# Projection split into two 64-row matmuls per node pair, with a two-bank PSUM target and node-strided evacuation

A Trainium2 kernel in raw Bass, reviewed for correctness before it was run.

## The reference

~~~python
import numpy as np
import jax
import jax.numpy as jnp
def _softmax(x, axis=-1):
    return jax.nn.softmax(x, axis=axis)
def _gelu(x):
    return jax.nn.gelu(x, approximate=True)
def _silu(x):
    return jax.nn.silu(x)
def _sigmoid(x):
    return jax.nn.sigmoid(x)
def _layernorm(x, axis=-1, eps=1e-5):
    m = jnp.mean(x, axis=axis, keepdims=True)
    v = jnp.var(x, axis=axis, keepdims=True)
    return (x - m) / jnp.sqrt(v + eps)
def _scatter_add(tgt, idx, src, axis=0):
    return tgt.at[idx].add(src)
def _segment_sum(src, seg, n):
    return jax.ops.segment_sum(src, seg, n)
kernel_name = 'mk_conv_seq_d1_conv_nhwc64_3f3014'
def setup_inputs(seed: int = 0):
    np.random.seed(seed)
    _w = jnp.asarray
    def _rec_inputs():
        import jax
        import jax.numpy as jnp
        _gk = jax.random.key(seed)
        x = -8.161e-05 + 0.9999 * jax.random.normal(jax.random.fold_in(_gk, 1), (8, 512, 207, 64), jnp.float32)
        return x
    x = _rec_inputs()
    def _L0_conv_setup():
        import jax, jax.numpy as jnp
        import numpy as np
        from jax import lax
        _DEC_LO = np.array([-0.010597401784997278, 0.032883011666982945, 0.030841381835986965, -0.18703481171888114, -0.02798376941698385, 0.6308807679295904, 0.7148465705525415, 0.23037781330885523], dtype=np.float32)
        _DEC_HI = np.array([-0.23037781330885523, 0.7148465705525415, -0.6308807679295904, -0.02798376941698385, 0.18703481171888114, 0.030841381835986965, -0.032883011666982945, -0.010597401784997278], dtype=np.float32)
        _L = 8
        _LEVEL = 3
        _ANA_K = jnp.asarray(np.stack([_DEC_LO[::-1].copy(), _DEC_HI[::-1].copy()]))[:, None, :]
        _SYN_K = jnp.asarray(np.stack([_DEC_LO, _DEC_HI]))[None, :, :]
        def _dwt(sig):
            out = lax.conv_general_dilated(sig[:, None, :], _ANA_K, (2,), [(_L - 2, _L - 1)], dimension_numbers=('NCH', 'OIH', 'NCH'))
            return (out[:, 0], out[:, 1])
        def _idwt(ca, cd):
            lhs = jnp.stack([ca, cd], axis=1)
            out = lax.conv_general_dilated(lhs, _SYN_K, (1,), [(1, 1)], lhs_dilation=(2,), dimension_numbers=('NCH', 'OIH', 'NCH'))
            return out[:, 0]
        key = jax.random.key(seed)
        ks = jax.random.split(key, 4)
        B, T, N, D = (8, 512, 207, 64)
        x = jax.random.normal(ks[0], (B, T, N, D), dtype=jnp.float32)
        component_weights = jax.random.normal(ks[1], (_LEVEL + 1, 1, 1, D, 1), dtype=jnp.float32) * 0.2
        proj_w = jax.random.normal(ks[2], (D, D), dtype=jnp.float32) * (1.0 / np.sqrt(D).astype(np.float32))
        proj_b = jax.random.normal(ks[3], (D,), dtype=jnp.float32) * 0.01
        return {'x': x, 'component_weights': component_weights, 'proj_w': proj_w, 'proj_b': proj_b}
    _L0_conv_all = _L0_conv_setup()
    _L0_conv_in = {k: v for k, v in _L0_conv_all.items() if k in ('component_weights', 'proj_w', 'proj_b', )}
    del _L0_conv_all
    return {
        "x": x,
        "L0_conv_component_weights": _L0_conv_in["component_weights"],
        "L0_conv_proj_w": _L0_conv_in["proj_w"],
        "L0_conv_proj_b": _L0_conv_in["proj_b"],
    }
def reference(x, L0_conv_component_weights, L0_conv_proj_w, L0_conv_proj_b):
    import jax
    import jax.numpy as jnp
    def _L0_conv_ref(x, component_weights, proj_w, proj_b):
        import jax, jax.numpy as jnp
        import numpy as np
        from jax import lax
        _DEC_LO = np.array([-0.010597401784997278, 0.032883011666982945, 0.030841381835986965, -0.18703481171888114, -0.02798376941698385, 0.6308807679295904, 0.7148465705525415, 0.23037781330885523], dtype=np.float32)
        _DEC_HI = np.array([-0.23037781330885523, 0.7148465705525415, -0.6308807679295904, -0.02798376941698385, 0.18703481171888114, 0.030841381835986965, -0.032883011666982945, -0.010597401784997278], dtype=np.float32)
        _L = 8
        _LEVEL = 3
        _ANA_K = jnp.asarray(np.stack([_DEC_LO[::-1].copy(), _DEC_HI[::-1].copy()]))[:, None, :]
        _SYN_K = jnp.asarray(np.stack([_DEC_LO, _DEC_HI]))[None, :, :]
        def _dwt(sig):
            out = lax.conv_general_dilated(sig[:, None, :], _ANA_K, (2,), [(_L - 2, _L - 1)], dimension_numbers=('NCH', 'OIH', 'NCH'))
            return (out[:, 0], out[:, 1])
        def _idwt(ca, cd):
            lhs = jnp.stack([ca, cd], axis=1)
            out = lax.conv_general_dilated(lhs, _SYN_K, (1,), [(1, 1)], lhs_dilation=(2,), dimension_numbers=('NCH', 'OIH', 'NCH'))
            return out[:, 0]
        B, T, N, D = x.shape
        sig = x.transpose(0, 2, 3, 1).reshape(-1, T)
        a = sig
        details = []
        for _ in range(_LEVEL):
            a, d = _dwt(a)
            details.append(d)
        coeffs = [a] + details[::-1]
        w = component_weights.reshape(_LEVEL + 1, D)
        enh = []
        for i, c in enumerate(coeffs):
            m = c.shape[-1]
            enh.append((c.reshape(-1, D, m) * w[i][None, :, None]).reshape(-1, m))
        rec = enh[0]
        for d in enh[1:]:
            rec = _idwt(rec[:, :d.shape[-1]], d)
        Tr = rec.shape[-1]
        if Tr > T:
            rec = rec[:, :T]
        elif Tr < T:
            rec = jnp.pad(rec, ((0, 0), (0, T - Tr)))
        xr = rec.reshape(B, N, D, T).transpose(0, 3, 1, 2)
        return x + xr @ proj_w.T + proj_b
    def _gn(v, G=32, eps=1e-5):
        B_, H_, W_, C_ = v.shape
        g = v.reshape(B_, H_, W_, G, C_ // G)
        m = jnp.mean(g, axis=(1, 2, 4), keepdims=True)
        s = jnp.var(g, axis=(1, 2, 4), keepdims=True)
        return ((g - m) / jnp.sqrt(s + eps)).reshape(v.shape)
    def _ln_c(v, eps=1e-6):
        m = jnp.mean(v, axis=-1, keepdims=True)
        s = jnp.var(v, axis=-1, keepdims=True)
        return (v - m) / jnp.sqrt(s + eps)
    def _ln_t(v, eps=1e-5):
        m = jnp.mean(v, axis=-1, keepdims=True)
        s = jnp.var(v, axis=-1, keepdims=True)
        return (v - m) / jnp.sqrt(s + eps)
    def _to_tokens(v):
        B_, H_, W_, C_ = v.shape
        return v.reshape(B_, H_ * W_, C_)
    def _from_tokens(t, like):
        return t.reshape(like.shape)
    x = _L0_conv_ref(x, L0_conv_component_weights, L0_conv_proj_w, L0_conv_proj_b)
    return x
_drawn_inputs = setup_inputs
def setup_inputs(seed=0):
    import zlib
    import numpy as np
    out = dict(_drawn_inputs(seed))
    spreads = {}
    factors = {'L0_conv_proj_b': 4.73}
    for name, (base, spread) in spreads.items():
        noise = np.random.default_rng([zlib.crc32(name.encode()), seed]).standard_normal(out[name].shape)
        drawn = base * np.exp(spread * noise) if base else spread * noise
        out[name] = jnp.asarray(drawn.astype(out[name].dtype))
    for name, factor in factors.items():
        out[name] = (out[name] * factor).astype(out[name].dtype)
    return out
~~~

## The kernel before

This version passed the check below.

~~~python
import concourse.bass as bass
from concourse import mybir
from contextlib import ExitStack
import numpy as np
BATCH, TIME, NODES, CHANNELS = 8, 512, 207, 64
LEVELS = 3
COMPONENTS = LEVELS + 1
PERIOD = 2 ** LEVELS
WINDOW = 13 * PERIOD
WINDOWS = -(-TIME // WINDOW)
FULL_WINDOWS = TIME // WINDOW
LAST = TIME - FULL_WINDOWS * WINDOW
STEP = WINDOW // PERIOD
CORE = [STEP, STEP, 2 * STEP, 4 * STEP]
HALO = [6, 6, 5, 3]
HALO_COLS = sum(HALO)
COLS = WINDOW + HALO_COLS
PART_WINDOWS = [3, 2]
PART_FIRST = [0, PART_WINDOWS[0]]
PART_COLS = [n * WINDOW + HALO_COLS for n in PART_WINDOWS]
ALL_COLS = sum(PART_COLS)
SEAM = PART_COLS[0] - HALO_COLS
SEAM_END = PART_COLS[0] + HALO_COLS
CHUNK_NODES = 9
CHUNKS = NODES // CHUNK_NODES
CHUNK = CHUNK_NODES * CHANNELS
UNIT = 2 * CHUNK
UNITS = BATCH * CHUNKS // 2
PAIRS = 3
PAIR = 2 * CHANNELS
GROUP = PAIRS * PAIR
GROUPS = UNIT // GROUP
SLOTS = 4
TURNS = UNITS // SLOTS
COEF_BUFS = 2 * PAIRS
DEC_LO = np.array([-0.010597401784997278, 0.032883011666982945, 0.030841381835986965, -0.18703481171888114,
                   -0.02798376941698385, 0.6308807679295904, 0.7148465705525415, 0.23037781330885523], np.float32)
DEC_HI = np.array([-0.23037781330885523, 0.7148465705525415, -0.6308807679295904, -0.02798376941698385,
                   0.18703481171888114, 0.030841381835986965, -0.032883011666982945, -0.010597401784997278],
                  np.float32)
def first_col(w):
    part = int(w >= PART_FIRST[1])
    return part * PART_COLS[0] + (w - PART_FIRST[part]) * WINDOW
def level_matrices(n):
    taps = len(DEC_LO)
    m = (n + 2 * taps - 3 - taps) // 2 + 1
    ana = np.zeros((2, m, n))
    syn = np.zeros((2, n, m))
    for f, h in enumerate((DEC_LO, DEC_HI)):
        for k in range(m):
            for j in range(taps):
                t = 2 * k + j - (taps - 2)
                if 0 <= t < n:
                    ana[f, k, t] = h[taps - 1 - j]
        for t in range(n):
            for j in range(taps):
                q = t + j - 1
                if q >= 0 and q % 2 == 0 and q // 2 < m:
                    syn[f, t, q // 2] = h[j]
    return ana, syn
def column_layout():
    cols = []
    for lo, hi in (([0] * 4, HALO), (HALO, CORE), (CORE, [c + h for c, h in zip(CORE, HALO)])):
        for i in range(COMPONENTS):
            cols += [(i, k) for k in range(lo[i], hi[i])]
    return cols
def window_matrices():
    n, to_parent, from_parent = TIME, np.eye(TIME), np.eye(TIME)
    analysis, synthesis = [], []
    for _ in range(LEVELS):
        ana, syn = level_matrices(n)
        analysis.insert(0, ana[1] @ to_parent)
        synthesis.insert(0, from_parent @ syn[1])
        to_parent, from_parent = ana[0] @ to_parent, from_parent @ syn[0]
        n = ana.shape[1]
    analysis.insert(0, to_parent)
    synthesis.insert(0, from_parent)
    t0 = WINDOW
    a = np.zeros((WINDOW, COLS), np.float32)
    s = np.zeros((COLS + 1, WINDOW), np.float32)
    for c, (i, k) in enumerate(column_layout()):
        a[:, c] = analysis[i][CORE[i] + k, t0:t0 + WINDOW]
        s[c, :] = synthesis[i][t0:t0 + WINDOW, CORE[i] + k]
    s[COLS, :] = 1.0
    return a, s
def wavelet_mix(nc, x, comp_w, w_t, bias, analysis_m, synthesis_m, out):
    fp32 = mybir.dt.float32
    fp32r = mybir.dt.float32r
    ALU = mybir.AluOpType
    ACT = mybir.ActivationFunctionType
    def full_windows(ap):
        return ap[:, 0:FULL_WINDOWS * WINDOW].rearrange(
            "b (w p) (c n) d -> b c p w (n d)", p=WINDOW, n=CHUNK_NODES)
    def last_window(ap):
        return ap[:, FULL_WINDOWS * WINDOW:TIME].rearrange("b p (c n) d -> b c p (n d)", n=CHUNK_NODES)
    x_full, x_last, out_full, out_last = full_windows(x), last_window(x), full_windows(out), last_window(out)
    with ExitStack() as ctx:
        def sb(name, shape, dtype=fp32):
            return ctx.enter_context(nc.sbuf_tensor(name, shape, dtype))
        def pb(name, shape):
            return ctx.enter_context(nc.psum_tensor(name, shape, fp32))
        def sem(name):
            return ctx.enter_context(nc.semaphore(name))
        x_sb = [sb(f"x_sb{s}", [WINDOW, WINDOWS, UNIT]) for s in range(SLOTS)]
        analysis_sb = sb("analysis_sb", [WINDOW, COLS])
        synthesis_sb = sb("synthesis_sb", [COLS + 1, WINDOW])
        synthesis_hi = sb("synthesis_hi", [COLS + 1, WINDOW], fp32r)
        synthesis_lo = sb("synthesis_lo", [COLS + 1, WINDOW], fp32r)
        w_sb = sb("w_sb", [PAIR, PAIR])
        comp_sb = sb("comp_sb", [PAIR, COMPONENTS])
        scale_sb = sb("scale_sb", [PAIR, ALL_COLS])
        bias_sb = sb("bias_sb", [COLS + 1, GROUP])
        seam_sb = [sb(f"seam_sb{i}", [PAIR, HALO_COLS]) for i in range(2)]
        coefs_sb = [sb(f"coefs_sb{i}", [PAIR, ALL_COLS]) for i in range(COEF_BUFS)]
        proj_hi = [sb(f"proj_hi{w}", [COLS + 1, GROUP], fp32r) for w in range(WINDOWS)]
        proj_lo = [sb(f"proj_lo{w}", [COLS + 1, GROUP], fp32r) for w in range(WINDOWS)]
        coefs_ps = [pb(f"coefs_ps{i}", [PAIR, 2, 512]) for i in range(2)]
        proj_ps = [pb(f"proj_ps{i}", [128, 512]) for i in range(2)]
        synth_ps = [pb(f"synth_ps{i}", [128, 512]) for i in range(2)]
        cleared = sem("cleared")
        analysis_loaded = sem("analysis_loaded")
        comp_loaded = sem("comp_loaded")
        w_loaded = sem("w_loaded")
        consts_loaded = sem("consts_loaded")
        scale_built = sem("scale_built")
        hi_built = sem("hi_built")
        lo_built = sem("lo_built")
        loaded = [[sem(f"loaded{s}_{half}") for half in range(2)] for s in range(SLOTS)]
        stored = [sem(f"stored{s}") for s in range(SLOTS)]
        analysed = sem("analysed")
        seam_added = sem("seam_added")
        scaled = sem("scaled")
        projected = sem("projected")
        hi_copied = sem("hi_copied")
        lo_copied = sem("lo_copied")
        synthesised = sem("synthesised")
        summed = sem("summed")
        CONSTS_LOADED = 16 * 2
        UNIT_DMAS = 4
        GROUPS_PER_TURN = SLOTS * GROUPS
        def rows(w):
            return WINDOW if w < FULL_WINDOWS else LAST
        block = ctx.enter_context(nc.Block())
        @block.sync
        def _(sp):
            def chunk_views(turn, s, half, full, last):
                chunk = turn * (2 * SLOTS) + 2 * s + half
                b, c = chunk // CHUNKS, chunk % CHUNKS
                cols = slice(half * CHUNK, (half + 1) * CHUNK)
                return ((full[b, c], x_sb[s][:, 0:FULL_WINDOWS, cols]),
                        (last[b, c], x_sb[s][0:LAST, FULL_WINDOWS, cols]))
            def load_unit(turn, s):
                for half in range(2):
                    for dram, slot in chunk_views(turn, s, half, x_full, x_last):
                        sp.dma_start(slot, dram).then_inc(loaded[s][half], 16)
            def store_chunk(turn, s, half):
                for dram, slot in chunk_views(turn, s, half, out_full, out_last):
                    sp.dma_start(dram, slot).then_inc(stored[s], 16)
            load_unit(0, 0)
            sp.wait_ge(consts_loaded, CONSTS_LOADED)
            for s in range(1, SLOTS - 1):
                load_unit(0, s)
            def turn_of(turn, first=False, last=False):
                for s in range(SLOTS):
                    for half in range(2):
                        groups = -(-(half + 1) * CHUNK // GROUP)
                        sp.wait_ge(summed, turn * (GROUPS_PER_TURN * WINDOWS) + (s * GROUPS + groups) * WINDOWS)
                        store_chunk(turn, s, half)
                    if s == 0:
                        if not first:
                            sp.wait_ge(stored[SLOTS - 1], turn * (16 * UNIT_DMAS))
                        load_unit(turn, SLOTS - 1)
                    elif not last:
                        sp.wait_ge(stored[s - 1], turn * (16 * UNIT_DMAS) + 16 * UNIT_DMAS)
                        load_unit(turn + 1, s - 1)
            turn_of(0, first=True)
            with sp.Fori(1, TURNS - 1) as turn:
                turn_of(turn)
            turn_of(TURNS - 1, last=True)
            for s in range(SLOTS):
                sp.wait_ge(stored[s], TURNS * 16 * UNIT_DMAS)
        @block.gpsimd
        def _(pool):
            pool.wait_ge(comp_loaded, 2 * 16)
            for part in range(2):
                at = part * PART_COLS[0]
                for lo, hi, reps in (([0] * COMPONENTS, HALO, PART_WINDOWS[part] + 1),
                                     (HALO, CORE, PART_WINDOWS[part])):
                    for i in range(COMPONENTS):
                        n = hi[i] - lo[i]
                        for r in range(reps):
                            c = r * WINDOW + at
                            last = nc.gpsimd.tensor_copy(scale_sb[:, c:c + n],
                                                         comp_sb[:, i:i + 1].to_broadcast([PAIR, n]))
                        at += n
            last.then_inc(scale_built, 1)
        @block.tensor
        def _(pe):
            pe.wait_ge(analysis_loaded, 16)
            def analyse(turn, s, g, p, first):
                done = (turn * GROUPS_PER_TURN + s * GROUPS + g) * PAIRS + p
                local = (s * GROUPS + g) * PAIRS + p
                if p == 0 and g < 2:
                    pe.wait_ge(loaded[s][g], turn * (8 * UNIT_DMAS) + 8 * UNIT_DMAS)
                if not (first and local < 2):
                    pe.wait_ge(scaled, done - 1)
                col = g * GROUP + p * PAIR
                for w in range(WINDOWS):
                    part = int(w >= PART_FIRST[1])
                    at = first_col(w) - part * PART_COLS[0]
                    mm = nc.tensor.matmul(coefs_ps[local % 2][:, part, at:at + COLS],
                                          x_sb[s][0:rows(w), w, col:col + PAIR], analysis_sb[0:rows(w), :],
                                          start=w == PART_FIRST[part],
                                          stop=w == PART_FIRST[part] + PART_WINDOWS[part] - 1,
                                          skip_group_check=True)
                mm.then_inc(analysed, 1)
            def project(turn, s, g, w, first):
                done = turn * GROUPS_PER_TURN + s * GROUPS + g
                local = (s * GROUPS + g) * WINDOWS + w
                if not (first and local < 2):
                    pe.wait_ge(lo_copied, done * WINDOWS + (w - 1))
                for p in range(PAIRS):
                    if w == 0:
                        pe.wait_ge(scaled, done * PAIRS + p + 1)
                    coefs = coefs_sb[((s * GROUPS + g) * PAIRS + p) % COEF_BUFS]
                    at = first_col(w)
                    mm = nc.tensor.matmul(proj_ps[local % 2][0:COLS, p * PAIR:(p + 1) * PAIR],
                                          coefs[:, at:at + COLS], w_sb[:, :], start=True, stop=True)
                mm.then_inc(projected, 1)
            def synthesise(turn, s, g, w, first):
                done = turn * GROUPS_PER_TURN + s * GROUPS + g
                local = (s * GROUPS + g) * WINDOWS + w
                pe.wait_ge(lo_copied, done * WINDOWS + (w + 1))
                if not (first and local < 2):
                    pe.wait_ge(summed, done * WINDOWS + (w - 1))
                rec = synth_ps[local % 2][0:rows(w), 0:GROUP]
                nc.tensor.matmul(rec, synthesis_lo[:, 0:rows(w)], proj_hi[w][:, :], start=True, stop=False)
                nc.tensor.matmul(rec, synthesis_hi[:, 0:rows(w)], proj_lo[w][:, :], start=False, stop=False)
                nc.tensor.matmul(rec, synthesis_hi[:, 0:rows(w)], proj_hi[w][:, :], start=False,
                                 stop=True).then_inc(synthesised, 1)
            def turn_of(turn, first=False, last=False):
                for s in range(SLOTS):
                    for g in range(GROUPS):
                        def analyse_ahead(p):
                            if g + 1 < GROUPS:
                                analyse(turn, s, g + 1, p, first)
                            elif s + 1 < SLOTS:
                                analyse(turn, s + 1, 0, p, first)
                            elif not last:
                                analyse(turn + 1, 0, 0, p, False)
                        def synthesise_behind(w):
                            if g > 0:
                                synthesise(turn, s, g - 1, w, first)
                            elif s > 0:
                                synthesise(turn, s - 1, GROUPS - 1, w, first)
                            elif not first:
                                synthesise(turn - 1, SLOTS - 1, GROUPS - 1, w, False)
                        project(turn, s, g, 0, first)
                        analyse_ahead(0)
                        synthesise_behind(3)
                        project(turn, s, g, 1, first)
                        synthesise_behind(4)
                        analyse_ahead(1)
                        project(turn, s, g, 2, first)
                        synthesise(turn, s, g, 0, first)
                        project(turn, s, g, 3, first)
                        analyse_ahead(2)
                        synthesise(turn, s, g, 1, first)
                        project(turn, s, g, 4, first)
                        synthesise(turn, s, g, 2, first)
            for p in range(PAIRS):
                analyse(0, 0, 0, p, True)
            pe.wait_ge(w_loaded, 2 * 16)
            pe.wait_ge(lo_built, 2)
            turn_of(0, first=True)
            with pe.Fori(1, TURNS - 1) as turn:
                turn_of(turn)
            turn_of(TURNS - 1, last=True)
            for w in (3, 4):
                synthesise(TURNS - 1, SLOTS - 1, GROUPS - 1, w, False)
        @block.scalar
        def _(act):
            halves = [slice(side * CHANNELS, (side + 1) * CHANNELS) for side in range(2)]
            for half in halves:
                act.dma_start(comp_sb[half, :], comp_w).then_inc(comp_loaded, 16)
            act.dma_start(analysis_sb[:, :], analysis_m).then_inc(analysis_loaded, 16)
            act.wait_ge(cleared, 2)
            for half in halves:
                act.dma_start(w_sb[half, half], w_t).then_inc(w_loaded, 16)
            act.dma_start(synthesis_sb[:, :], synthesis_m).then_inc(consts_loaded, 16)
            act.dma_start(bias_sb[COLS:COLS + 1, :], bias).then_inc(consts_loaded, 16)
            act.wait_ge(consts_loaded, CONSTS_LOADED)
            nc.scalar.activation(synthesis_hi[:, :], synthesis_sb[:, :], ACT.Copy).then_inc(hi_built, 1)
            for w in range(WINDOWS):
                last = nc.scalar.activation(proj_hi[w][:, :], bias_sb[:, :], ACT.Copy)
            last.then_inc(hi_built, 1)
            act.wait_ge(lo_built, 2)
            def turn_of(turn, first=False):
                for s in range(SLOTS):
                    for g in range(GROUPS):
                        for w in range(WINDOWS):
                            done = (turn * GROUPS_PER_TURN + s * GROUPS + g) * WINDOWS
                            local = (s * GROUPS + g) * WINDOWS + w
                            act.wait_ge(projected, done + (w + 1))
                            if not (first and local < WINDOWS):
                                act.wait_ge(synthesised, done + (w + 1 - WINDOWS))
                            nc.scalar.activation(proj_hi[w][0:COLS, :], proj_ps[local % 2][0:COLS, 0:GROUP],
                                                 ACT.Copy).then_inc(hi_copied, 1)
            turn_of(0, first=True)
            with act.Fori(1, TURNS) as turn:
                turn_of(turn)
        @block.vector
        def _(dve):
            nc.vector.memset(w_sb[:, :], 0.0).then_inc(cleared, 1)
            nc.vector.memset(bias_sb[:, :], 0.0).then_inc(cleared, 1)
            dve.wait_ge(hi_built, 1)
            nc.vector.tensor_tensor(synthesis_lo[:, :], synthesis_sb[:, :], synthesis_hi[:, :].bitcast(fp32),
                                    ALU.subtract).then_inc(lo_built, 1)
            dve.wait_ge(hi_built, 2)
            for w in range(WINDOWS):
                last = nc.vector.tensor_tensor(proj_lo[w][:, :], bias_sb[:, :], proj_hi[w][:, :].bitcast(fp32),
                                               ALU.subtract)
            last.then_inc(lo_built, 1)
            dve.wait_ge(lo_built, 2)
            dve.wait_ge(scale_built, 1)
            def scale_pair(turn, s, g, p, first):
                done = turn * GROUPS_PER_TURN + s * GROUPS + g
                local = (s * GROUPS + g) * PAIRS + p
                ps, sbuf, seam = coefs_ps[local % 2], coefs_sb[local % COEF_BUFS], seam_sb[local % 2]
                own = SEAM_END - PART_COLS[0]
                dve.wait_ge(analysed, done * PAIRS + (p + 1))
                if p == 0 and not (first and s * GROUPS + g < 2):
                    dve.wait_ge(projected, done * WINDOWS - WINDOWS)
                nc.vector.tensor_copy(seam[:, :], ps[:, 0, SEAM:PART_COLS[0]]).then_inc(seam_added, 1)
                nc.vector.tensor_tensor(sbuf[:, 0:SEAM], ps[:, 0, 0:SEAM], scale_sb[:, 0:SEAM], ALU.mult)
                dve.wait_ge(seam_added, (done * PAIRS + p) * 2 + 1)
                nc.vector.tensor_tensor(seam[:, :], ps[:, 1, 0:HALO_COLS], seam[:, :],
                                        ALU.add).then_inc(seam_added, 1)
                nc.vector.tensor_tensor(sbuf[:, SEAM_END:ALL_COLS], ps[:, 1, own:PART_COLS[1]],
                                        scale_sb[:, SEAM_END:ALL_COLS], ALU.mult)
                dve.wait_ge(seam_added, (done * PAIRS + p) * 2 + 2)
                nc.vector.tensor_tensor(sbuf[:, SEAM:SEAM_END].rearrange("c (two k) -> c two k", two=2),
                                        seam[:, None, :].to_broadcast([PAIR, 2, HALO_COLS]),
                                        scale_sb[:, SEAM:SEAM_END].rearrange("c (two k) -> c two k", two=2),
                                        ALU.mult).then_inc(scaled, 1)
            def split_low(turn, s, g, w):
                done = (turn * GROUPS_PER_TURN + s * GROUPS + g) * WINDOWS
                local = (s * GROUPS + g) * WINDOWS + w
                dve.wait_ge(hi_copied, done + (w + 1))
                nc.vector.tensor_tensor(proj_lo[w][0:COLS, :], proj_ps[local % 2][0:COLS, 0:GROUP],
                                        proj_hi[w][0:COLS, :].bitcast(fp32), ALU.subtract).then_inc(lo_copied, 1)
            def add_window(turn, s, g, w):
                done = (turn * GROUPS_PER_TURN + s * GROUPS + g) * WINDOWS
                local = (s * GROUPS + g) * WINDOWS + w
                dve.wait_ge(synthesised, done + (w + 1))
                cols = x_sb[s][0:rows(w), w, g * GROUP:(g + 1) * GROUP]
                nc.vector.tensor_tensor(cols, synth_ps[local % 2][0:rows(w), 0:GROUP], cols,
                                        ALU.add).then_inc(summed, 1)
            def turn_of(turn, first=False, last=False):
                for s in range(SLOTS):
                    for g in range(GROUPS):
                        def scale_ahead(p):
                            if g + 1 < GROUPS:
                                scale_pair(turn, s, g + 1, p, first)
                            elif s + 1 < SLOTS:
                                scale_pair(turn, s + 1, 0, p, first)
                            elif not last:
                                scale_pair(turn + 1, 0, 0, p, False)
                        def add_behind(w):
                            if g > 0:
                                add_window(turn, s, g - 1, w)
                            elif s > 0:
                                add_window(turn, s - 1, GROUPS - 1, w)
                            elif not first:
                                add_window(turn - 1, SLOTS - 1, GROUPS - 1, w)
                        split_low(turn, s, g, 0)
                        scale_ahead(0)
                        add_behind(3)
                        split_low(turn, s, g, 1)
                        add_behind(4)
                        scale_ahead(1)
                        split_low(turn, s, g, 2)
                        add_window(turn, s, g, 0)
                        split_low(turn, s, g, 3)
                        scale_ahead(2)
                        add_window(turn, s, g, 1)
                        split_low(turn, s, g, 4)
                        add_window(turn, s, g, 2)
            for p in range(PAIRS):
                scale_pair(0, 0, 0, p, True)
            turn_of(0, first=True)
            with dve.Fori(1, TURNS - 1) as turn:
                turn_of(turn)
            turn_of(TURNS - 1, last=True)
            for w in (3, 4):
                add_window(TURNS - 1, SLOTS - 1, GROUPS - 1, w)
def kernel(x, L0_conv_component_weights, L0_conv_proj_w, L0_conv_proj_b):
    import concourse.bacc as bacc
    from concourse.bass_utils import run_bass_kernel_spmd
    analysis_m, synthesis_m = window_matrices()
    arrays = {
        "x": np.ascontiguousarray(x),
        "comp_w": np.ascontiguousarray(np.asarray(L0_conv_component_weights).reshape(COMPONENTS, CHANNELS).T),
        "w_t": np.ascontiguousarray(np.asarray(L0_conv_proj_w).T),
        "bias": np.tile(np.asarray(L0_conv_proj_b).reshape(1, CHANNELS), (1, 2 * PAIRS)),
        "analysis_m": analysis_m,
        "synthesis_m": synthesis_m,
    }
    nc = bacc.Bacc("TRN2", target_bir_lowering=False, num_devices=1)
    args = [nc.dram_tensor(name, a.shape, mybir.dt.from_np(a.dtype), kind="ExternalInput").ap()
            for name, a in arrays.items()]
    out = nc.dram_tensor("out", (BATCH, TIME, NODES, CHANNELS), mybir.dt.float32, kind="ExternalOutput").ap()
    wavelet_mix(nc, *args, out)
    result = run_bass_kernel_spmd(nc, [arrays], core_ids=[0])
    return result.results[0]["out"]
~~~

## The change

The channel projection used a 128x128 block-diagonal weight so that one matmul handled a pair of nodes, half of it multiplying zeros. This version keeps the 64x64 weight once in each partition half and issues one 64-row matmul per node. The two row tiles of the PE array can then work side by side, each writing its own PSUM bank. Both banks now hold one window's projection, so the projection waits for the previous window's evacuation. ScalarE and VectorE read the two banks with one strided pattern that restores the pair-major column order.

~~~diff
--- before.py
+++ after.py
@@ -105,18 +105,18 @@
         analysis_sb = sb("analysis_sb", [WINDOW, COLS])
         synthesis_sb = sb("synthesis_sb", [COLS + 1, WINDOW])
         synthesis_hi = sb("synthesis_hi", [COLS + 1, WINDOW], fp32r)
         synthesis_lo = sb("synthesis_lo", [COLS + 1, WINDOW], fp32r)
-        w_sb = sb("w_sb", [PAIR, PAIR])
+        w_sb = sb("w_sb", [PAIR, CHANNELS])
         comp_sb = sb("comp_sb", [PAIR, COMPONENTS])
         scale_sb = sb("scale_sb", [PAIR, ALL_COLS])
         bias_sb = sb("bias_sb", [COLS + 1, GROUP])
         seam_sb = [sb(f"seam_sb{i}", [PAIR, HALO_COLS]) for i in range(2)]
         coefs_sb = [sb(f"coefs_sb{i}", [PAIR, ALL_COLS]) for i in range(COEF_BUFS)]
         proj_hi = [sb(f"proj_hi{w}", [COLS + 1, GROUP], fp32r) for w in range(WINDOWS)]
         proj_lo = [sb(f"proj_lo{w}", [COLS + 1, GROUP], fp32r) for w in range(WINDOWS)]
         coefs_ps = [pb(f"coefs_ps{i}", [PAIR, 2, 512]) for i in range(2)]
-        proj_ps = [pb(f"proj_ps{i}", [128, 512]) for i in range(2)]
+        proj_ps = pb("proj_ps", [128, 2, 512])
         synth_ps = [pb(f"synth_ps{i}", [128, 512]) for i in range(2)]
         cleared = sem("cleared")
         analysis_loaded = sem("analysis_loaded")
         comp_loaded = sem("comp_loaded")
@@ -137,8 +137,12 @@
         summed = sem("summed")
         CONSTS_LOADED = 16 * 2
         UNIT_DMAS = 4
         GROUPS_PER_TURN = SLOTS * GROUPS
+        def by_node(ap):
+            return ap.rearrange("c (p two e) -> c two p e", two=2, e=CHANNELS)
+        def projected_rows(m):
+            return proj_ps[0:m, :, 0:GROUP // 2].rearrange("c two (p e) -> c two p e", e=CHANNELS)
         def rows(w):
             return WINDOW if w < FULL_WINDOWS else LAST
         block = ctx.enter_context(nc.Block())
         @block.sync
@@ -216,17 +220,19 @@
                 mm.then_inc(analysed, 1)
             def project(turn, s, g, w, first):
                 done = turn * GROUPS_PER_TURN + s * GROUPS + g
                 local = (s * GROUPS + g) * WINDOWS + w
-                if not (first and local < 2):
-                    pe.wait_ge(lo_copied, done * WINDOWS + (w - 1))
+                if not (first and local < 1):
+                    pe.wait_ge(lo_copied, done * WINDOWS + w)
                 for p in range(PAIRS):
                     if w == 0:
                         pe.wait_ge(scaled, done * PAIRS + p + 1)
                     coefs = coefs_sb[((s * GROUPS + g) * PAIRS + p) % COEF_BUFS]
                     at = first_col(w)
-                    mm = nc.tensor.matmul(proj_ps[local % 2][0:COLS, p * PAIR:(p + 1) * PAIR],
-                                          coefs[:, at:at + COLS], w_sb[:, :], start=True, stop=True)
+                    for node in range(2):
+                        half = slice(node * CHANNELS, (node + 1) * CHANNELS)
+                        mm = nc.tensor.matmul(proj_ps[0:COLS, node, p * CHANNELS:(p + 1) * CHANNELS],
+                                              coefs[half, at:at + COLS], w_sb[half, :], start=True, stop=True)
                 mm.then_inc(projected, 1)
             def synthesise(turn, s, g, w, first):
                 done = turn * GROUPS_PER_TURN + s * GROUPS + g
                 local = (s * GROUPS + g) * WINDOWS + w
@@ -283,11 +289,11 @@
             halves = [slice(side * CHANNELS, (side + 1) * CHANNELS) for side in range(2)]
             for half in halves:
                 act.dma_start(comp_sb[half, :], comp_w).then_inc(comp_loaded, 16)
             act.dma_start(analysis_sb[:, :], analysis_m).then_inc(analysis_loaded, 16)
-            act.wait_ge(cleared, 2)
+            act.wait_ge(cleared, 1)
             for half in halves:
-                act.dma_start(w_sb[half, half], w_t).then_inc(w_loaded, 16)
+                act.dma_start(w_sb[half, :], w_t).then_inc(w_loaded, 16)
             act.dma_start(synthesis_sb[:, :], synthesis_m).then_inc(consts_loaded, 16)
             act.dma_start(bias_sb[COLS:COLS + 1, :], bias).then_inc(consts_loaded, 16)
             act.wait_ge(consts_loaded, CONSTS_LOADED)
             nc.scalar.activation(synthesis_hi[:, :], synthesis_sb[:, :], ACT.Copy).then_inc(hi_built, 1)
@@ -303,16 +309,15 @@
                             local = (s * GROUPS + g) * WINDOWS + w
                             act.wait_ge(projected, done + (w + 1))
                             if not (first and local < WINDOWS):
                                 act.wait_ge(synthesised, done + (w + 1 - WINDOWS))
-                            nc.scalar.activation(proj_hi[w][0:COLS, :], proj_ps[local % 2][0:COLS, 0:GROUP],
+                            nc.scalar.activation(by_node(proj_hi[w][0:COLS, :]), projected_rows(COLS),
                                                  ACT.Copy).then_inc(hi_copied, 1)
             turn_of(0, first=True)
             with act.Fori(1, TURNS) as turn:
                 turn_of(turn)
         @block.vector
         def _(dve):
-            nc.vector.memset(w_sb[:, :], 0.0).then_inc(cleared, 1)
             nc.vector.memset(bias_sb[:, :], 0.0).then_inc(cleared, 1)
             dve.wait_ge(hi_built, 1)
             nc.vector.tensor_tensor(synthesis_lo[:, :], synthesis_sb[:, :], synthesis_hi[:, :].bitcast(fp32),
                                     ALU.subtract).then_inc(lo_built, 1)
@@ -344,12 +349,11 @@
                                         scale_sb[:, SEAM:SEAM_END].rearrange("c (two k) -> c two k", two=2),
                                         ALU.mult).then_inc(scaled, 1)
             def split_low(turn, s, g, w):
                 done = (turn * GROUPS_PER_TURN + s * GROUPS + g) * WINDOWS
-                local = (s * GROUPS + g) * WINDOWS + w
                 dve.wait_ge(hi_copied, done + (w + 1))
-                nc.vector.tensor_tensor(proj_lo[w][0:COLS, :], proj_ps[local % 2][0:COLS, 0:GROUP],
-                                        proj_hi[w][0:COLS, :].bitcast(fp32), ALU.subtract).then_inc(lo_copied, 1)
+                nc.vector.tensor_tensor(by_node(proj_lo[w][0:COLS, :]), projected_rows(COLS),
+                                        by_node(proj_hi[w][0:COLS, :].bitcast(fp32)), ALU.subtract).then_inc(lo_copied, 1)
             def add_window(turn, s, g, w):
                 done = (turn * GROUPS_PER_TURN + s * GROUPS + g) * WINDOWS
                 local = (s * GROUPS + g) * WINDOWS + w
                 dve.wait_ge(synthesised, done + (w + 1))
~~~

## The check

The check is the build for the chip, then a run in the instruction-level simulator with its race detector on. The run must end, and the outputs must be finite and agree with the reference within bounds. The ways it can end:

A. it passes
B. a data race: two accesses to the same memory (SBUF, PSUM or DRAM) that nothing orders, a PSUM bank conflict among them
C. a semaphore race: a wait that different increments can meet, or an increment or clear that is not ordered with a wait and can change what the wait sees
D. deadlock or hang: instructions wait on each other for ever, whether the build finds the cycle, the simulator stops, or the run times out
E. NaN or inf turns up in an output or on the way
F. wrong values: finite, but they differ from the reference by more than the check allows
G. a read of memory that was never written or still holds another tile's data, or an access out of bounds
H. the build refuses the kernel: no space, an operand or instruction that the hardware rules do not allow, or a check of the builder such as low-precision accumulation
I. the chip stops the program with an error

## The review, before the run

**PSUM target.** `proj_ps = pb("proj_ps", [128, 2, 512])` takes two banks. With `coefs_ps` (4) and `synth_ps` (2) the total is still 8. Node 0 uses partitions 0-63 and bank 0; node 1 uses 64-127 and bank 1. The Trainium skill's PSUM page says matmuls of different row tiles must not write one bank at once. Here each row tile has its own bank, and neighbours such as (p, node 1) and (p+1, node 0) also differ in bank. Each matmul output is 64 columns inside one bank.

**Reuse of the target.** The two alternating buffers are gone, so every window overwrites the last one. `pe.wait_ge(lo_copied, done * WINDOWS + w)` asks for exactly the number of windows before this one, and only local 0 of the first turn skips it. `split_low` waits for `hi_copied`, so a `lo_copied` count covers ScalarE's read too. ScalarE reads window w+1 only after `projected`, which follows `lo_copied` for w. No two engines meet in these banks.

**Completion signal.** `mm.then_inc(projected, 1)` sits on the last of six matmuls (p=2, node=1), in a different row tile from the one before it. The skill's TensorE page records that matmuls finish in program order across tiles, so one increment covers all six. This deserves the least trust, because a detector that treated row tiles as unordered would object. `projected` still counts one per window, so the `coefs_sb` reuse wait `done * WINDOWS - WINDOWS` keeps its meaning.

**Deadlock under the stricter wait.**
- Project 1 needs split 0, the first VectorE item of the group.
- Project 2 needs split 1. Before it come scale_ahead 0 and add_behind 3, whose matmuls PE issued before project 1.
- Project 3 needs split 2, behind add_behind 4 and scale_ahead 1. Both producers precede project 2.
- Project 4 needs split 3, behind add 0; synthesise 0 precedes project 3.
- The next group's project 0 needs split 4, behind scale_ahead 2 and add 1. Analyse_ahead 2 and synthesise 1 precede project 4.
- ScalarE's wait on `synthesised` refers to the previous group, whose windows 3 and 4 are synthesised before project 2.
- The loads depend on sums of much earlier groups, so no cycle runs through SP.

**Constants.** One memset now increments `cleared`, and the only waiter asks for 1. `w_sb[half, :]` receives a full 64x64 copy in each half, so nothing is unwritten. PE waits `w_loaded` for 32, two DMAs of 16. The bias memset still precedes the bias-row DMA.

**Layout.** `by_node` maps column p·128 + node·64 + e to [node, p, e]. `projected_rows` reads bank node, column p·64 + e, over 192 = 3·64 columns. Both shapes are [124, 2, 3, 64], and the order equals the old `p * PAIR` layout. Every column read was written by the three p slices.

**Operand rules.** The patterns have three free dimensions, which fits the 3-D form of `tensor_tensor`. VectorE has one PSUM input; its SBUF operands start at partition 0. Stepping 512 fp32 into the next bank is legal for engine reads. Stationary and moving operands both start at partition 0 or both at 64, valid row tile positions. The fp32 matmul at partition 64 is new here; no rule shown forbids it.

**Written bits.** Each projection matmul is a complete group with `start=True, stop=True`. Clearing the bank's bits for p=1 cannot damage p=0, which is finished and never accumulated again.

**Numerics.** Only products with zero are dropped; the fp32 high/low split is unchanged.

Chances: A 85, B 5, C 1, D 2, E 1, F 2, G 1, H 3, I 0.

Forecast: A

## The result

The version passed the check. It also gave the right result on a Trainium2 chip.

## Which parts matter

Each of these was run through the same check:

- the change without its part at lines 220 to 221 (from `if not (first and local < 2):`) of the kernel before: failed with a data race ("PsumBankConflict: PSUM bank conflict (core 0): Activation READ(proj_ps) and the earlier PE WRITE(proj_ps) both use PSUM bank 4, partitions 0-31, and nothing orders them: the earlier instruction is PE instruction #29 and engine Activation is only synchronized with PE instructions through #21. Two engines may not access one 2048-byte PSUM bank within the same 32-partition quadrant at the same time, reads included and whether or not their bytes overlap (here partitions 0-123 on PE and 0-123 on Activation): the bank is one single-ported RAM per partition and")
- the change without its part at lines 227 to 289 (from `mm = nc.tensor.matmul(proj_ps[local % 2][0:COLS, p * PAIR:(p + 1) * PA`) of the kernel before: was refused by the build ("IndexError: slice (Some(0), Some(124), None) for dimension 0 is out of range [0, 2] for [2, 512] /   line 201, in wavelet_mix: @block.tensor /   line 279, in _: turn_of(0, first=True)")
- the change without its part at lines 314 to 351 (from `nc.vector.memset(w_sb[:, :], 0.0).then_inc(cleared, 1)`) of the kernel before: was refused by the build ("IndexError: slice (Some(0), Some(124), None) for dimension 0 is out of range [0, 2] for [2, 512] /   line 318, in wavelet_mix: @block.vector /   line 397, in _: turn_of(0, first=True)")

## Why

The version holds because a tighter wait makes up for the lost second buffer.

**Reuse of `proj_ps`.** Before, `proj_ps[local % 2]` let window w+1 be written while window w was being read. Now each window uses both banks, one per node, so that alternation is gone.

The line `pe.wait_ge(lo_copied, done * WINDOWS + w)` asks for every window before this one. Before window 3 of a group, for example, it needs all earlier groups and windows 0, 1 and 2. Only the first window of the kernel skips it. `split_low` waits for `hi_copied`, and ScalarE raises that on finishing its own read. One `lo_copied` count therefore covers both readers.

The run without this part decides the point. With the old `done * WINDOWS + (w - 1)`, window w-1 may still be unread when PE writes window w, and the skip for `local < 2` leaves the second window unguarded too. The detector reported a `PsumBankConflict` between "Activation READ(proj_ps)" and "the earlier PE WRITE(proj_ps)". Both span partitions 0-123, so no quadrant split separates them. If the instruction numbers count matmuls from one, #1 to #15 are the first analysis, #16 to #21 window 0's projection and #22 to #26 `analyse_ahead(0)`, so #29 is the third matmul of window 1's projection in the first turn (p=1, node 0), which the `local < 2` skip lets go without a wait. Whether wrong values would also follow is not run.

**One increment for six matmuls.** `mm.then_inc(projected, 1)` follows the p=2, node=1 matmul only. The same message says Activation "is only synchronized with PE instructions through #21". The detector thus treats an increment on a PE matmul as covering the PE matmuls before it. The full version passed on that basis, and the chip run agreed.

**Two row tiles.** Node 0 uses partitions 0-63 and `proj_ps[0:COLS, 0, ...]`; node 1 uses 64-127 and `proj_ps[0:COLS, 1, ...]`. The second index of `proj_ps` selects the 2 KiB bank, since 512 fp32 fill one. Sending both nodes to one bank could put two row tiles on it at once, which the PSUM page cited in the review lists as a collision. That slip is not run.

**Order of columns.** `by_node` and `projected_rows` both give [node, p, e] with shape [124, 2, 3, 64]. Column p·128 + node·64 + e of `proj_hi` therefore receives bank `node`, column p·64 + e. Using `by_node` on only one of `proj_lo` and `proj_hi` in the subtraction would pair columns of different nodes, if the build accepted the differing shapes; that is not run.

The two other runs with a part left out stopped in the build with an `IndexError` on the old `proj_ps[local % 2]` indexing. They show that neither the PE writer nor the VectorE reader can keep the old indexing on the new shape, and say nothing about the order of columns. The passing comparison and the right chip result support the order.

**Weights and constants.** `w_sb[half, :]` is filled by two 64x64 loads, so the memset and its count on `cleared` could go. The remaining wait asks for 1 and one memset supplies it.

**Progress.** The stricter wait closes no cycle. Project w+1 needs split w, and every VectorE item ahead of that split uses matmuls that PE issues before project w+1. The passing run confirms that the kernel ends.

**Not settled.** No timing is shown. Whether the two row tiles overlap in practice, and whether that outweighs the lost double buffering, stays open.

## On a chip

A simulator pass leaves open whether real row tiles, which may run at the same time, keep to the completion order and bank separation that this code relies on; the Trainium skill's PSUM and TensorE pages give rules for both. Here a Trainium2 run also gave the right result, so the doubt is closed for correctness in that run, while speed on the chip is not shown.

## The review in hindsight

The forecast of A was right. The deciding step was the count under "Reuse of the target": the wait "asks for exactly the number of windows before this one", and a `lo_copied` count "covers ScalarE's read too". The run with the old wait restored failed in bank 4, on `proj_ps`, the target that this step protects.

The place named as least trusted, the single `projected` increment, held. The ablation message shows the detector counting earlier PE matmuls as covered by a later matmul's increment.

One gap is real but small. The deadlock section lists what VectorE needs before each split, yet it leaves out the waits inside `synthesise` and `analyse`, which can also hold PE before the next `project`. For example, `synthesise` for window 1 waits for `summed` to reach `done * WINDOWS`, which is `add_behind(4)`. VectorE does that before split 2, so the conclusion stands, but the review did not write this step down.

## What to carry to other kernels

When a change turns two alternating PSUM buffers into one target, recount the writer's wait: it must require every earlier use to be read, and the exemption for the first trips must shrink by the same step. Check that the semaphore waited on comes from the last reader, with the other readers ordered before it. When a matmul is split into row tiles, give tiles that may run together separate banks, and change the writer and every reader of the new layout in one step.
